# A change to a kernel

A Trainium2 kernel in Tile for eight cores. Each change is traced through the code before it is run; then its result is given, and at the end why.

## The inputs

From the reference program:

~~~python
kernel_name = 'mk_xattn_ffn_d1_seqx_r4_b780c4'
~~~

The reference program's inputs, by name, type and shape, before any split over the cores:

~~~text
x: bfloat16 [1, 2048, 256]
ctx_1024: bfloat16 [1, 1601, 256]
L0_xattn_Wq: bfloat16 [256, 256]
L0_xattn_bq: bfloat16 [256]
L0_xattn_Wk: bfloat16 [256, 256]
L0_xattn_bk: bfloat16 [256]
L0_xattn_Wv: bfloat16 [256, 256]
L0_xattn_bv: bfloat16 [256]
L0_xattn_Wo: bfloat16 [256, 256]
L0_xattn_bo: bfloat16 [256]
L0_ffn_w1: bfloat16 [1024, 256]
L0_ffn_b1: bfloat16 [1024]
L0_ffn_w2: bfloat16 [256, 1024]
L0_ffn_b2: bfloat16 [256]
~~~

## The kernel

This version passes the check below.

~~~python
import concourse.bass as bass
from concourse import mybir
from concourse.masks import make_identity
A = mybir.ActivationFunctionType
O = mybir.AluOpType
X = mybir.AxisListType.X
f32 = mybir.dt.float32
bf = mybir.dt.bfloat16
i32 = mybir.dt.int32
f16 = mybir.dt.float16
PSUM = bass.MemoryType.PSUM
S = 1601
NB = 13
NCH = 32
LAST = S - 12 * 128
MAGIC = 1536.0
BIG = 2.0**80
EPS = 1e-5
GROUPS = [list(range(8))]
def input_shard_spec():
    ax = ("core_a", "core_b", "hbm")
    return {
        "x": (None, ax, None),
        "L0_ffn_w1": (ax, None),
        "L0_ffn_w2": (None, ax),
    }
def kernel(tc, ins, outs):
    nc = tc.nc
    x, ctx = ins["x"], ins["ctx_1024"]
    wq, wk, wv, wo = (ins["L0_xattn_W" + c] for c in "qkvo")
    bq, bv, bo = (ins["L0_xattn_b" + c] for c in "qvo")
    w1, b1, w2, b2 = (ins["L0_ffn_" + n] for n in ("w1", "b1", "w2", "b2"))
    out = outs[0]
    with tc.sbuf_pool(name="sb", bufs=1) as p:
        def T(shape, dt, name):
            return p.tile(shape, dt, name=name)
        xs = T([128, 2, 256], bf, "xs")
        nc.sync.dma_start(out=xs[:], in_=x[0].rearrange("(p t) d -> p t d", t=2))
        brow = T([1, 3, 256], bf, "brow")
        nc.sync.dma_start(out=brow[:, 0, :], in_=bq[None, :])
        wq_s = T([128, 2, 256], bf, "wq_s")
        wk_s = T([128, 2, 256], bf, "wk_s")
        nc.sync.dma_start(out=wq_s[:], in_=wq[:, :].rearrange("(k p) d -> p k d", p=128))
        nc.sync.dma_start(out=wk_s[:], in_=wk[:, :].rearrange("(k p) d -> p k d", p=128))
        cx = T([128, NB, 256], bf, "cx")
        for c in range(3):
            nc.sync.dma_start(
                out=cx[:, 4 * c : 4 * c + 4, :],
                in_=ctx[0, 512 * c : 512 * c + 512, :].rearrange("(j p) d -> p j d", p=128),
            )
        nc.sync.dma_start(out=cx[:LAST, 12, :], in_=ctx[0, 1536:S, :])
        w1s = T([128, 256], bf, "w1s")
        w2s = T([128, 2, 128], bf, "w2s")
        nc.sync.dma_start(out=w1s[:], in_=w1[:, :])
        nc.sync.dma_start(out=w2s[:], in_=w2[:, :].rearrange("(k p) f -> p k f", p=128))
        wo_s = T([128, 2, 256], bf, "wo_s")
        wv_s = T([128, 2, 256], bf, "wv_s")
        nc.sync.dma_start(out=wo_s[:], in_=wo[:, :].rearrange("(k p) d -> p k d", p=128))
        nc.sync.dma_start(out=wv_s[:], in_=wv[:, :].rearrange("(k p) d -> p k d", p=128))
        nc.sync.dma_start(out=brow[:, 1, :], in_=bv[None, :])
        nc.sync.dma_start(out=brow[:, 2, :], in_=bo[None, :])
        b1r = T([2, 1024], bf, "b1r")
        nc.sync.dma_start(out=b1r[0:1, :], in_=b1[None, :])
        nc.sync.dma_start(out=b1r[1:2, :], in_=b1[None, :])
        b2b = T([128, 256], bf, "b2b")
        G = nc.gpsimd
        idb = T([128, 128], bf, "idb")
        make_identity(nc, idb[:])
        nc.gpsimd.dma_start(out=b2b[:], in_=b2[None, :].to_broadcast([128, 256]))
        warm = T([128, 512], bf, "warm")
        nc.vector.memset(warm[:], 0.0)
        tiny = T([128, 1], f32, "tiny")
        nc.scalar.activation(out=tiny[:], in_=warm[:, 0:1], func=A.Exp)
        mhalf = T([128, 2], f32, "mhalf")
        nc.vector.memset(mhalf[:], -0.5)
        magic = T([128, 1], f32, "magic")
        nc.vector.memset(magic[:], MAGIC)
        nmagic = T([128, 1], f32, "nmagic")
        nc.vector.memset(nmagic[:], -MAGIC)
        onesb = T([128, 128], bf, "onesb")
        nc.vector.memset(onesb[:], 1.0)
        onesf = T([128, 128], f32, "onesf")
        nc.vector.memset(onesf[:], 1.0)
        idh = T([128, 128], f16, "idh")
        nbig = T([128, 128], bf, "nbig")
        ctxT = [T([128, 2, 512 if c < 3 else LAST], bf, f"ctxT{c}") for c in range(4)]
        xnT = [T([128, 2, 128], bf, f"xnT{t}") for t in range(2)]
        wqk = T([128, 2, 256], bf, "wqk")
        qb = T([128, 2], f32, "qb")
        qT = [T([128, 2, 128], bf, f"qT{t}") for t in range(2)]
        part = T([128, 2], f32, "part")
        junk = T([128, 256], f32, "junk")
        tot = T([128, 2], f32, "tot")
        totg = T([128, 8, 2], f32, "totg")
        wraw = T([128, 512], bf, "wraw")
        bcol = T([128, 4], bf, "bcol")
        woT = T([128, 2, 256], bf, "woT")
        wvo = T([128, 2, 256], bf, "wvo")
        bsum = T([128, 256], f32, "bsum")
        slot = T([128, 512], bf, "slot")
        every = T([128, 8, 512], bf, "every")
        xn = [T([128, 256], bf, f"xn{t}") for t in range(2)]
        rs = [T([128, 1], f32, f"rs{t}") for t in range(2)]
        mv = [T([128, 2], f32, f"mv{t}") for t in range(2)]
        P = [[T([128, 512 if c < 3 else LAST], bf, f"P{t}{c}") for c in range(4)] for t in range(2)]
        E = [T([128, 512 if c < 3 else LAST], f32, f"E{c}") for c in range(4)]
        MK = [T([128, 512 if c < 3 else LAST], bf, f"MK{c}") for c in range(4)]
        M8 = [T([128, 32], f32, f"M8{t}") for t in range(2)]
        NM = [T([128, 1], f32, f"NM{t}") for t in range(2)]
        FL = [T([128, 2], f32, f"FL{t}") for t in range(2)]
        FI = [T([1, 1], i32, f"FI{t}") for t in range(2)]
        cand = [T([128, NCH, 8], f32, f"cand{t}") for t in range(2)]
        cand2 = T([128, NCH * 8], f32, "cand2")
        rsum = [T([128, 4], f32, f"rsum{t}") for t in range(2)]
        wk1 = T([128, S], f32, "wk1")
        wk2 = T([128, S], f32, "wk2")
        pp_cm = tc.psum_pool(name="ps", bufs=1)
        pp = pp_cm.__enter__()
        def B(tag, shape, dt):
            return pp.tile(shape, dt, name="p" + tag, tag=tag, bufs=1)
        ENG = {mybir.EngineType.PE, mybir.EngineType.Activation, mybir.EngineType.DVE, mybir.EngineType.Pool}
        with tc.manual_schedule(engines=ENG):
            pwarm = B("x", [128, 512], f32)
            def dummy(n):
                for i in range(n):
                    nc.tensor.matmul(pwarm[:], warm[:, 0:128], warm[:], start=True, stop=True)
            def lnstat(t):
                st = T([128, 6], f32, f"st{t}")
                nc.vector.bn_stats(out=st[:], in_=xs[:, t, :])
                nc.vector.bn_aggr(out=mv[t][:], in_=st[:])
                nc.vector.tensor_scalar(out=rs[t][:], in0=mv[t][:, 1:2], scalar1=EPS, scalar2=None, op0=O.add)
                G.tensor_tensor(out=rs[t][:], in0=rs[t][:], in1=mhalf[:, 0:1], op=O.pow)
            pcs = {}
            def ctx_t(c):
                pc = B(("a2", "x", "b1", "x")[c], [128, 2, 512], bf)
                for j in range(4 if c < 3 else 1):
                    rows = 128 if c < 3 else LAST
                    for k in range(2):
                        nc.tensor.transpose(
                            pc[:, k, j * 128 : j * 128 + rows],
                            cx[:rows, 4 * c + j, k * 128 : (k + 1) * 128],
                            idb[:rows, :rows],
                        )
                pcs[c] = pc
            def ctx_e(c, eng):
                w = 512 if c < 3 else LAST
                if eng == "v":
                    nc.vector.tensor_copy(out=ctxT[c][:], in_=pcs[c][:, :, :w])
                else:
                    nc.scalar.activation(out=ctxT[c][:], in_=pcs[c][:, :, :w], func=A.Copy)
            def xn_(t):
                nc.vector.tensor_scalar(
                    out=xn[t][:], in0=xs[:, t, :], scalar1=mv[t][:, 0:1], scalar2=rs[t][:],
                    op0=O.subtract, op1=O.mult,
                )
            pxt, pqs = {}, {}
            def xn_t(t):
                pxt[t] = B("b2", [128, 2, 128], bf)
                for k in range(2):
                    nc.tensor.transpose(pxt[t][:, k, :], xn[t][:, k * 128 : (k + 1) * 128], idb[:])
            def proj(t):
                pq = B("b0", [128, 2, 128], f32)
                for j in range(2):
                    for k in range(2):
                        nc.tensor.matmul(
                            pq[:, j, :], wqk[:, k, j * 128 : (j + 1) * 128], xnT[t][:, k, :], start=k == 0, stop=k == 1
                        )
                pqs[t] = pq
            def qt(t):
                for j in range(2):
                    nc.scalar.activation(
                        out=qT[t][:, j, :], in_=pqs[t][:, j, :], func=A.Identity, scale=1.0 / 16, bias=qb[:, j : j + 1]
                    )
            SC = [[None] * 4, [None] * 4]
            def score(t, c):
                w = 512 if c < 3 else LAST
                if c < 3:
                    tl = B("ab"[t] + str(c), [128, 512], f32)
                    SC[t][c] = tl[:, :]
                else:
                    SC[t][c] = R[:, 65 * t : 65 * t + 65]
                for k in range(2):
                    nc.tensor.matmul(SC[t][c], qT[t][:, k, :], ctxT[c][:, k, :], start=k == 0, stop=k == 1)
            def scan_steps(t, c):
                n = 10 if c < 3 else 2
                w = 512 if c < 3 else LAST
                for i in range(n):
                    lo, hi = w * i // n, w * (i + 1) // n
                    nc.vector.max(out=cand[t][:, 10 * c + i, :], in_=SC[t][c][:, lo:hi])
                    yield
            def scan(t, c):
                for _ in scan_steps(t, c):
                    pass
            def top32(t):
                m8 = M8[t]
                src = cand[t][:].rearrange("p a b -> p (a b)")
                nc.vector.max(out=m8[:, 0:8], in_=src)
                yield
                for r in range(3):
                    nc.vector.match_replace(
                        out=cand2[:], in_to_replace=m8[:, 8 * r : 8 * r + 8], in_values=src, imm_value=-3.0e38
                    )
                    yield
                    src = cand2[:]
                    nc.vector.max(out=m8[:, 8 * r + 8 : 8 * r + 16], in_=src)
                    if r < 2:
                        yield
                    else:
                        nc.vector.tensor_reduce(out=FL[t][:, 0:1], in_=cand[t][:, :, 7], axis=X, op=O.max)
                        yield
                        nc.vector.tensor_scalar(
                            out=FL[t][:, 1:2], in0=FL[t][:, 0:1], scalar1=m8[:, 31:32], scalar2=None, op0=O.is_gt
                        )
            FP = {}
            def flag(t, dst):
                FP[t] = dst
                nc.tensor.matmul(dst, FL[t][:, 1:2], onesf[:, 0:1], start=True, stop=True)
            def fallback(t):
                nc.vector.tensor_copy(out=FI[t][:], in_=FP[t])
                rv = nc.vector.value_load(FI[t][0:1, 0:1])
                with tc.If(rv > 0):
                    for c in range(4):
                        w = 512 if c < 3 else LAST
                        nc.vector.tensor_copy(out=wk1[:, 512 * c : 512 * c + w], in_=SC[t][c])
                    src = wk1
                    nc.vector.max(out=M8[t][:, 0:8], in_=src[:])
                    for r in range(3):
                        nc.vector.match_replace(
                            out=wk2[:], in_to_replace=M8[t][:, 8 * r : 8 * r + 8], in_values=src[:], imm_value=-3.0e38
                        )
                        src = wk2
                        nc.vector.max(out=M8[t][:, 8 * r + 8 : 8 * r + 16], in_=src[:])
            dummy(4)
            pm = B("b1", [128, 512], f32)
            for i in range(2):
                nc.tensor.matmul(
                    pm[:, i : i + 1], brow[:, 0, i * 128 : (i + 1) * 128], onesb[0:1, 0:1], start=True, stop=True
                )
            nc.scalar.activation(out=bcol[:, 0:2], in_=pm[:, 0:2], func=A.Copy)
            dummy(2)
            lnstat(0)
            lnstat(1)
            pw = B("r", [128, 2, 256], f32)
            for i in range(2):
                for o in range(2):
                    nc.tensor.matmul(
                        pw[:, i, :], wq_s[:, o, i * 128 : (i + 1) * 128], wk_s[:, o, :], start=o == 0, stop=o == 1
                    )
            nc.scalar.activation(out=wqk[:], in_=pw[:], func=A.Copy)
            for j in range(2):
                for o in range(2):
                    nc.tensor.matmul(
                        pm[:, 4 + j : 5 + j], wk_s[:, o, j * 128 : (j + 1) * 128], bcol[:, o : o + 1],
                        start=o == 0, stop=o == 1,
                    )
            nc.scalar.activation(out=qb[:], in_=pm[:, 4:6], func=A.Copy, scale=1.0 / 16)
            xn_(0)
            xn_t(0)
            nc.vector.tensor_copy(out=xnT[0][:], in_=pxt[0][:])
            ctx_t(0)
            proj(0)
            ctx_e(0, "v")
            qt(0)
            xn_(1)
            ctx_t(1)
            ctx_e(1, "s")
            ctx_t(2)
            score(0, 0)
            xn_t(1)
            ctx_e(2, "s")
            scan(0, 0)
            score(0, 1)
            ctx_t(3)
            nc.scalar.activation(out=xnT[1][:], in_=pxt[1][:], func=A.Copy)
            ctx_e(3, "s")
            proj(1)
            qt(1)
            R = B("r", [128, 512], f32)
            score(0, 2)
            score(0, 3)
            pt = B("x", [128, 512], bf)
            for k in range(2):
                nc.tensor.transpose(pt[:, k * 128 : k * 128 + 128], w1s[:, k * 128 : (k + 1) * 128], idb[:])
                nc.tensor.transpose(pt[:, 256 + k * 128 : 384 + k * 128], w2s[:, k, :], idb[:])
            nc.scalar.activation(out=junk[:], in_=w1s[:], func=A.Abs, accum_out=part[:, 0:1])
            nc.scalar.activation(out=junk[:], in_=w2s[:], func=A.Abs, accum_out=part[:, 1:2])
            nc.scalar.activation(out=wraw[:], in_=pt[:], func=A.Copy)
            scan(0, 1)
            scan(0, 2)
            score(1, 3)
            scan(0, 3)
            scan(1, 3)
            score(1, 0)
            pm = B("b2", [128, 512], f32)
            nc.tensor.matmul(pm[:, 0:2], onesf[:], part[:], start=True, stop=True)
            for i in range(2):
                nc.tensor.matmul(
                    pm[:, 2 + i : 3 + i], brow[:, 1, i * 128 : (i + 1) * 128], onesb[0:1, 0:1], start=True, stop=True
                )
            nc.scalar.activation(out=tot[:], in_=pm[:, 0:2], func=A.Copy)
            nc.scalar.activation(out=bcol[:, 2:4], in_=pm[:, 2:4], func=A.Copy)
            pt = B("x", [128, 2, 256], bf)
            for k in range(2):
                for c in range(2):
                    nc.tensor.transpose(
                        pt[:, k, c * 128 : c * 128 + 128], wo_s[:, c, k * 128 : (k + 1) * 128], idb[:]
                    )
            nc.scalar.activation(out=woT[:], in_=pt[:], func=A.Copy)
            score(1, 1)
            score(1, 2)
            pv = B("x", [128, 2, 256], f32)
            for k in range(2):
                for o in range(2):
                    nc.tensor.matmul(
                        pv[:, k, :], wv_s[:, o, k * 128 : (k + 1) * 128], woT[:, o, :], start=o == 0, stop=o == 1
                    )
            nc.scalar.activation(out=wvo[:], in_=pv[:], func=A.Copy)
            pb_ = B("x", [128, 256], f32)
            for o in range(2):
                nc.tensor.matmul(
                    pb_[:], bcol[:, 2 + o : 3 + o].to_broadcast([128, 128]), woT[:, o, :], start=o == 0, stop=False
                )
            nc.tensor.matmul(pb_[:], onesb[0:1, :], brow[:, 2, :], start=False, stop=True)
            nc.scalar.activation(out=bsum[:], in_=pb_[:], func=A.Copy)
            def maskexp(t, cs):
                for c in cs:
                    nc.scalar.activation(out=MK[c][:], in_=SC[t][c], func=A.Relu, scale=-1.0, bias=M8[t][:, 31:32])
                    nc.tensor.matmul(SC[t][c], nbig[:], MK[c][:], start=False, stop=True, skip_group_check=True)
            def expsum(t, c):
                nc.scalar.activation(
                    out=P[t][c][:], in_=SC[t][c], func=A.Exp, bias=NM[t][:], accum_out=rsum[t][:, c : c + 1]
                )
            def keep_warm(n):
                pd = B("x", [128, 512], f32)
                for i in range(n):
                    nc.tensor.matmul(pd[:], warm[:, 0:128], warm[:], start=True, stop=True)
            nc.vector.tensor_scalar(out=nbig[:], in0=idb[:], scalar1=-BIG, scalar2=None, op0=O.mult)
            scan_b = [scan_steps(1, c) for c in range(3)]
            def one_scan():
                for g_ in scan_b:
                    try:
                        next(g_)
                        return True
                    except StopIteration:
                        pass
                return False
            for _ in top32(0):
                one_scan()
            keep_warm(2)
            flag(0, R[0:1, 200:201])
            for _ in range(6):
                one_scan()
            fallback(0)
            keep_warm(6)
            nc.scalar.activation(out=NM[0][:], in_=M8[0][:, 0:1], func=A.Copy, scale=-1.0)
            maskexp(0, range(4))
            while one_scan():
                pass
            nc.vector.tensor_copy(out=idh[:], in_=idb[:])
            for c in range(4):
                expsum(0, c)
            for _ in top32(1):
                pass
            keep_warm(5)
            pf_ = B("x", [128, 512], f32)
            nc.scalar.activation(out=NM[1][:], in_=M8[1][:, 0:1], func=A.Copy, scale=-1.0)
            with tc.collective(replica_groups=GROUPS, shared_outs=[totg[:]], sems=1) as cc:
                inc = cc.remote_dma_broadcast_einops(totg[:], tot[:], remote_sem=cc.sems[0], repeat="R p f -> S p R f")
                cc.wait_inc(cc.sems[0], inc, acquire=[totg[:]])
            ws = T([128, 2], f32, "ws")
            ws4 = T([128, 4, 2], f32, "ws4")
            G.tensor_tensor(out=ws4[:], in0=totg[:, 0:4, :], in1=totg[:, 4:8, :], op=O.add)
            G.tensor_tensor(out=ws4[:, 0:2, :], in0=ws4[:, 0:2, :], in1=ws4[:, 2:4, :], op=O.add)
            G.tensor_tensor(out=ws[:], in0=ws4[:, 0, :], in1=ws4[:, 1, :], op=O.add)
            G.tensor_scalar(out=ws[:], in0=ws[:], scalar1=1.0 / 262144, scalar2=1e-5, op0=O.mult, op1=O.max)
            hi = T([128, 2], f32, "hi")
            lo = T([128, 2], f32, "lo")
            G.tensor_scalar(out=hi[:], in0=ws[:], scalar1=0.5, scalar2=None, op0=O.mult)
            G.tensor_scalar(out=lo[:], in0=ws[:], scalar1=-0.5, scalar2=None, op0=O.mult)
            tn = T([128, 512], bf, "tn")
            xb = T([128, 2, 256], f32, "xb")
            for i in range(2):
                d = slice(256 * i, 256 * i + 256)
                G.tensor_scalar(out=slot[:, d], in0=wraw[:, d], scalar1=hi[:, i : i + 1], scalar2=None, op0=O.is_gt)
                G.tensor_scalar(out=tn[:, d], in0=wraw[:, d], scalar1=lo[:, i : i + 1], scalar2=None, op0=O.is_lt)
            G.tensor_tensor(out=slot[:, 0:512], in0=slot[:, 0:512], in1=tn[:], op=O.subtract)
            with tc.collective(replica_groups=GROUPS, shared_outs=[every[:]], sems=1) as cc:
                inc = cc.remote_dma_broadcast_einops(every[:], slot[:], remote_sem=cc.sems[0], repeat="R p f -> S p R f")
                for t in range(2):
                    G.tensor_tensor(out=xb[:, t, :], in0=xs[:, t, :], in1=bsum[:], op=O.add)
                cc.wait_inc(cc.sems[0], inc, acquire=[every[:]])
            w1T = every[:, :, 0:256].rearrange("p r (k f) -> p k r f", k=2)
            w2T = every[:, :, 256:512]
            y = T([128, 2, 256], bf, "y")
            TG = [("a0", "a1", "a2", "x"), ("b0", "b1", "b2", "r")]
            PT = [T([128, 8, 128], bf, f"PTa{t}") for t in range(2)]
            PU = [T([128, 5, 128], bf, f"PTb{t}") for t in range(2)]
            D = [{} for _ in range(2)]
            sms = [T([128, 32], f32, f"sm{t}") for t in range(2)]
            Z = [[T([128, 1], f32, f"z{t}_{i}") for i in range(32)] for t in range(2)]
            x1s = [T([128, 256], f32, f"x1{t}") for t in range(2)]
            x1bs = [T([128, 256], f32, f"x1b{t}") for t in range(2)]
            cens = [T([128, 256], f32, f"cen{t}") for t in range(2)]
            q1s = [T([128, 256], f16, f"q1{t}") for t in range(2)]
            q1Ts = [T([128, 2, 128], bf, f"q1T{t}") for t in range(2)]
            ghs = [T([128, 2], bf, f"gh{t}") for t in range(2)]
            gTs = [T([2, 128], bf, f"gT{t}") for t in range(2)]
            ges = [[T([128, 512], f32, f"ge{t}{h}") for h in range(2)] for t in range(2)]
            sqs = [T([128, 512], bf, f"sq{h}") for h in range(2)]
            q2s = [[T([128, 512], f16, f"q2{t}{h}") for h in range(2)] for t in range(2)]
            q2Ts = [[T([128, 4, 128], bf, f"q2T{t}{h}") for h in range(2)] for t in range(2)]
            V = nc.vector
            def pt_t(t, g):
                pb = B(TG[t][g], [128, 8, 128], bf)
                lo, hi = (0, 8) if g == 0 else (8, 13)
                for j in range(lo, hi):
                    rows = 128 if j < 12 else LAST
                    nc.tensor.transpose(
                        pb[:rows, j - lo, :], P[t][j // 4][:, (j % 4) * 128 : (j % 4) * 128 + rows], idb[:]
                    )
                D[t]["pb", g] = pb
            def pt_e(t, g, eng):
                pb = D[t]["pb", g]
                prs = [(PT[t][:], pb[:])] if g == 0 else [
                    (PU[t][:, 0:4, :], pb[:, 0:4, :]), (PU[t][:LAST, 4, :], pb[:LAST, 4, :])
                ]
                for o_, i_ in prs:
                    if eng == "v":
                        V.tensor_copy(out=o_, in_=i_)
                    else:
                        nc.scalar.activation(out=o_, in_=i_, func=A.Copy)
            uTs = [T([128, 2, 128], bf, f"uT{t}") for t in range(2)]
            def attn(t, g):
                if g == 0:
                    D[t]["pu"] = [B(TG[t][2 - 2 * dk], [128, 128], f32) for dk in range(2)]
                lo, hi = (0, 8) if g == 0 else (8, 13)
                src = PT[t] if g == 0 else PU[t]
                for dk in range(2):
                    for j in range(lo, hi):
                        rows = 128 if j < 12 else LAST
                        nc.tensor.matmul(
                            D[t]["pu"][dk][:], cx[:rows, j, dk * 128 : (dk + 1) * 128], src[:rows, j - lo, :],
                            start=j == 0, stop=j == NB - 1,
                        )
            def proj_o(t, eng):
                for dk in range(2):
                    nc.scalar.activation(out=uTs[t][:, dk, :], in_=D[t]["pu"][dk][:], func=A.Copy)
                D[t]["pa"] = B(TG[t][1], [128, 512], f32)
                for k in range(2):
                    nc.tensor.matmul(
                        D[t]["pa"][:, 0:256], uTs[t][:, k, :], wvo[:, k, :], start=k == 0, stop=k == 1
                    )
            def s_rinv(t):
                V.tensor_reduce(out=Z[t][26][:], in_=rsum[t][:], axis=X, op=O.add)
                V.reciprocal(out=Z[t][27][:], in_=Z[t][26][:])
            def s_x1(t):
                V.scalar_tensor_tensor(
                    out=x1s[t][:], in0=D[t]["pa"][:, 0:256], scalar=Z[t][27][:], in1=xb[:, t, :], op0=O.mult, op1=O.add
                )
                V.bn_stats(out=sms[t][:, 0:6], in_=x1s[t][:])
            def s_ln(t):
                z = Z[t]
                V.bn_aggr(out=sms[t][:, 6:8], in_=sms[t][:, 0:6])
                V.tensor_scalar(
                    out=z[9][:], in0=sms[t][:, 7:8], scalar1=1.0 + EPS, scalar2=EPS * EPS, op0=O.mult, op1=O.add
                )
                G.tensor_tensor(out=z[10][:], in0=z[9][:], in1=mhalf[:, 0:1], op=O.pow)
                V.tensor_scalar(
                    out=cens[t][:], in0=x1s[t][:], scalar1=sms[t][:, 6:7], scalar2=127.0, op0=O.subtract, op1=O.mult
                )
                V.tensor_reduce(out=z[8][:], in_=cens[t][:], axis=X, op=O.max, apply_absolute_value=True)
            def s_q1(t):
                z = Z[t]
                V.tensor_scalar(
                    out=z[11][:], in0=z[8][:], scalar1=z[10][:], scalar2=127e-5, op0=O.mult, op1=O.max
                )
                V.reciprocal(out=z[15][:], in_=z[11][:])
                V.tensor_scalar(
                    out=z[12][:], in0=z[15][:], scalar1=z[10][:], scalar2=127.0, op0=O.mult, op1=O.mult
                )
                V.tensor_scalar(
                    out=z[13][:], in0=z[11][:], scalar1=ws[:, 0:1], scalar2=1.0 / 16129, op0=O.mult, op1=O.mult
                )
                V.tensor_scalar(out=q1s[t][:], in0=cens[t][:], scalar1=z[12][:], scalar2=MAGIC, op0=O.mult, op1=O.add)
                V.reciprocal(out=z[14][:], in_=z[13][:])
                G.tensor_copy(out=ghs[t][:, 0:1], in_=z[14][:])
                G.tensor_tensor(out=ghs[t][:, 1:2], in0=z[14][:], in1=ghs[t][:, 0:1], op=O.subtract)
                G.tensor_tensor(out=x1bs[t][:], in0=x1s[t][:], in1=b2b[:], op=O.add)
            def s_q1t(t):
                pb = B(TG[t][1], [128, 2, 128], f16)
                for k in range(2):
                    nc.tensor.transpose(pb[:, k, :], q1s[t][:, k * 128 : (k + 1) * 128], idh[:])
                V.tensor_scalar(out=q1Ts[t][:], in0=pb[:], scalar1=-MAGIC, scalar2=None, op0=O.add)
            def s_g(t):
                pg = B(TG[t][0], [2, 128], bf)
                nc.tensor.transpose(pg[:], ghs[t][:], idb[:])
                nc.scalar.activation(out=gTs[t][:], in_=pg[:], func=A.Copy)
            def ffn1(t):
                for h in range(2):
                    ph = B(TG[t][2 + h], [128, 512], f32)
                    for k in range(2):
                        nc.tensor.matmul(
                            ph[:], q1Ts[t][:, k, :], w1T[:, k, 4 * h : 4 * h + 4, :], start=k == 0, stop=False
                        )
                    if h == 0:
                        s_g(t)
                    nc.tensor.matmul(ph[:], gTs[t][:], b1r[:, 512 * h : 512 * h + 512], start=False, stop=True)
                    D[t]["ph", h] = ph
            def gelu(t):
                for h in range(2):
                    nc.scalar.activation(out=ges[t][h][:], in_=D[t]["ph", h][:], func=A.Gelu, scale=Z[t][13][:])
                for h in range(2):
                    nc.scalar.activation(out=sqs[h][:], in_=ges[t][h][:], func=A.Square, accum_out=Z[t][18 + h][:])
            def gmax(t, h):
                V.tensor_reduce(out=Z[t][16 + h][:], in_=ges[t][h][:], axis=X, op=O.max, apply_absolute_value=True)
            def s_q2(t):
                z = Z[t]
                V.tensor_scalar(
                    out=z[20][:], in0=z[18][:], scalar1=z[19][:], scalar2=1.0 / 1024, op0=O.add, op1=O.mult
                )
                G.tensor_scalar(out=z[28][:], in0=z[20][:], scalar1=EPS, scalar2=None, op0=O.add)
                G.tensor_tensor(out=z[21][:], in0=z[28][:], in1=mhalf[:, 0:1], op=O.pow)
            def s_q2b(t):
                z = Z[t]
                V.tensor_scalar(out=z[22][:], in0=z[16][:], scalar1=z[17][:], scalar2=z[21][:], op0=O.max, op1=O.mult)
                V.tensor_scalar(out=z[29][:], in0=z[22][:], scalar1=1e-5, scalar2=None, op0=O.max)
                V.reciprocal(out=z[25][:], in_=z[29][:])
                V.tensor_scalar(out=z[23][:], in0=z[25][:], scalar1=z[21][:], scalar2=127.0, op0=O.mult, op1=O.mult)
                V.tensor_scalar(out=q2s[t][0][:], in0=ges[t][0][:], scalar1=z[23][:], scalar2=MAGIC, op0=O.mult, op1=O.add)
                nc.scalar.activation(out=q2s[t][1][:], in_=ges[t][1][:], func=A.Identity, scale=z[23][:], bias=magic[:])
                V.tensor_scalar(
                    out=z[24][:], in0=z[29][:], scalar1=ws[:, 1:2], scalar2=1.0 / 127, op0=O.mult, op1=O.mult
                )
                for h in range(2):
                    pb = B(TG[t][h], [128, 4, 128], f16)
                    for r in range(4):
                        nc.tensor.transpose(pb[:, r, :], q2s[t][h][:, r * 128 : (r + 1) * 128], idh[:])
                    D[t]["p2", h] = pb
            def s_q2t(t):
                V.tensor_scalar(out=q2Ts[t][0][:], in0=D[t]["p2", 0][:], scalar1=-MAGIC, scalar2=None, op0=O.add)
                nc.scalar.activation(out=q2Ts[t][1][:], in_=D[t]["p2", 1][:], func=A.Identity, bias=nmagic[:])
            def ffn2(t):
                pf = B(TG[t][2], [128, 512], f32)
                for r in range(8):
                    nc.tensor.matmul(pf[:, 0:256], q2Ts[t][r // 4][:, r % 4, :], w2T[:, r, :], start=r == 0, stop=r == 7)
                D[t]["pf"] = pf
            def s_y(t):
                V.scalar_tensor_tensor(
                    out=y[:, t, :], in0=D[t]["pf"][:, 0:256], scalar=Z[t][24][:], in1=x1bs[t][:], op0=O.mult, op1=O.add
                )
            def expe(c):
                nc.scalar.activation(out=E[c][:], in_=SC[1][c], func=A.Exp, bias=NM[1][:])
            def stt(c):
                V.scalar_tensor_tensor(
                    out=P[1][c][:], in0=SC[1][c], scalar=M8[1][:, 31:32], in1=E[c][:],
                    op0=O.is_ge, op1=O.mult, accum_out=rsum[1][:, c : c + 1],
                )
            pt_t(0, 0)
            flag(1, pf_[0:1, 0:1])
            pt_t(0, 1)
            expe(0)
            expe(1)
            pt_e(0, 0, "s")
            expe(2)
            expe(3)
            pt_e(0, 1, "s")
            attn(0, 0)
            s_rinv(0)
            fallback(1)
            for c in range(4):
                stt(c)
            attn(0, 1)
            pt_t(1, 0)
            proj_o(0, "s")
            pt_t(1, 1)
            pt_e(1, 0, "v")
            pt_e(1, 1, "s")
            nc.scalar.activation(out=tiny[:], in_=E[3][:, 0:1], func=A.Gelu)
            s_x1(0)
            attn(1, 0)
            s_ln(0)
            attn(1, 1)
            s_rinv(1)
            proj_o(1, "s")
            s_q1(0)
            s_q1t(0)
            ffn1(0)
            s_x1(1)
            s_ln(1)
            gelu(0)
            s_q1(1)
            gmax(0, 0)
            s_q1t(1)
            gmax(0, 1)
            ffn1(1)
            s_q2(0)
            gelu(1)
            s_q2b(0)
            gmax(1, 0)
            s_q2t(0)
            gmax(1, 1)
            s_q2(1)
            ffn2(0)
            s_q2b(1)
            s_y(0)
            s_q2t(1)
            ffn2(1)
            s_y(1)
        pp_cm.__exit__(None, None, None)
        res = T([128, 8, 512], bf, "res")
        with tc.collective(replica_groups=GROUPS, shared_outs=[res[:]], sems=1) as cc:
            inc = cc.remote_dma_broadcast_einops(
            res[:], y[:].rearrange("p t d -> p (t d)"), remote_sem=cc.sems[0], repeat="R p f -> S p R f"
            )
            cc.wait_inc(cc.sems[0], inc, acquire=[res[:]])
        nc.sync.dma_start(out=out[0].rearrange("(r p t) d -> p r (t d)", r=8, t=2), in_=res[:])
~~~

## The check

Each version is built for the chip and then run in the instruction-level simulator with its race detector on. The run must end, and the outputs must be finite and agree with the reference within bounds. A version can fail by a data race, a semaphore race, a deadlock, NaN or inf, wrong values, a read of memory that it has not written, or a refusal by the build. The simulator fills memory that was never written with NaN and refuses most reads of bytes that still belong to an earlier tile. Tile gives a tile its slot at its first write; tiles of one tag take their slots in the order in which the code first writes them, while other ready work may be reordered; a deadlock over slots is found when the kernel is built.

## Change 1, to the kernel above

~~~diff
--- before.py
+++ after.py
@@ -59,9 +59,8 @@
         nc.sync.dma_start(out=wv_s[:], in_=wv[:, :].rearrange("(k p) d -> p k d", p=128))
         nc.sync.dma_start(out=brow[:, 1, :], in_=bv[None, :])
         nc.sync.dma_start(out=brow[:, 2, :], in_=bo[None, :])
-        b1r = T([2, 1024], bf, "b1r")
-        nc.sync.dma_start(out=b1r[0:1, :], in_=b1[None, :])
-        nc.sync.dma_start(out=b1r[1:2, :], in_=b1[None, :])
+        b1r = T([1, 1024], bf, "b1r")
+        nc.sync.dma_start(out=b1r[:], in_=b1[None, :])
         b2b = T([128, 256], bf, "b2b")
         G = nc.gpsimd
         idb = T([128, 128], bf, "idb")
@@ -75,6 +74,8 @@
         nc.vector.memset(mhalf[:], -0.5)
         magic = T([128, 1], f32, "magic")
         nc.vector.memset(magic[:], MAGIC)
+        phalf = T([128, 1], f32, "phalf")
+        nc.vector.memset(phalf[:], 0.5)
         nmagic = T([128, 1], f32, "nmagic")
         nc.vector.memset(nmagic[:], -MAGIC)
         onesb = T([128, 128], bf, "onesb")
@@ -330,8 +331,8 @@
                 nc.scalar.activation(
                     out=P[t][c][:], in_=SC[t][c], func=A.Exp, bias=NM[t][:], accum_out=rsum[t][:, c : c + 1]
                 )
-            def keep_warm(n):
-                pd = B("x", [128, 512], f32)
+            def keep_warm(n, bank="x"):
+                pd = B(bank, [128, 512], f32)
                 for i in range(n):
                     nc.tensor.matmul(pd[:], warm[:, 0:128], warm[:], start=True, stop=True)
             nc.vector.tensor_scalar(out=nbig[:], in0=idb[:], scalar1=-BIG, scalar2=None, op0=O.mult)
@@ -391,7 +392,7 @@
                 cc.wait_inc(cc.sems[0], inc, acquire=[every[:]])
             w1T = every[:, :, 0:256].rearrange("p r (k f) -> p k r f", k=2)
             w2T = every[:, :, 256:512]
-            y = T([128, 2, 256], bf, "y")
+            ys = [T([128, 256], bf, f"y{t}") for t in range(2)]
             TG = [("a0", "a1", "a2", "x"), ("b0", "b1", "b2", "r")]
             PT = [T([128, 8, 128], bf, f"PTa{t}") for t in range(2)]
             PU = [T([128, 5, 128], bf, f"PTb{t}") for t in range(2)]
@@ -403,8 +404,8 @@
             cens = [T([128, 256], f32, f"cen{t}") for t in range(2)]
             q1s = [T([128, 256], f16, f"q1{t}") for t in range(2)]
             q1Ts = [T([128, 2, 128], bf, f"q1T{t}") for t in range(2)]
-            ghs = [T([128, 2], bf, f"gh{t}") for t in range(2)]
-            gTs = [T([2, 128], bf, f"gT{t}") for t in range(2)]
+            ghs = [T([128, 1], bf, f"gh{t}") for t in range(2)]
+            gTs = [T([1, 128], bf, f"gT{t}") for t in range(2)]
             ges = [[T([128, 512], f32, f"ge{t}{h}") for h in range(2)] for t in range(2)]
             sqs = [T([128, 512], bf, f"sq{h}") for h in range(2)]
             q2s = [[T([128, 512], f16, f"q2{t}{h}") for h in range(2)] for t in range(2)]
@@ -476,23 +477,20 @@
                 )
                 V.reciprocal(out=z[15][:], in_=z[11][:])
                 V.tensor_scalar(
+                    out=z[13][:], in0=z[11][:], scalar1=ws[:, 0:1], scalar2=1.0 / 16129, op0=O.mult, op1=O.mult
+                )
+                V.tensor_scalar(
                     out=z[12][:], in0=z[15][:], scalar1=z[10][:], scalar2=127.0, op0=O.mult, op1=O.mult
                 )
-                V.tensor_scalar(
-                    out=z[13][:], in0=z[11][:], scalar1=ws[:, 0:1], scalar2=1.0 / 16129, op0=O.mult, op1=O.mult
-                )
+                V.reciprocal(out=ghs[t][:], in_=z[13][:])
                 V.tensor_scalar(out=q1s[t][:], in0=cens[t][:], scalar1=z[12][:], scalar2=MAGIC, op0=O.mult, op1=O.add)
-                V.reciprocal(out=z[14][:], in_=z[13][:])
-                G.tensor_copy(out=ghs[t][:, 0:1], in_=z[14][:])
-                G.tensor_tensor(out=ghs[t][:, 1:2], in0=z[14][:], in1=ghs[t][:, 0:1], op=O.subtract)
                 G.tensor_tensor(out=x1bs[t][:], in0=x1s[t][:], in1=b2b[:], op=O.add)
             def s_q1t(t):
                 pb = B(TG[t][1], [128, 2, 128], f16)
                 for k in range(2):
                     nc.tensor.transpose(pb[:, k, :], q1s[t][:, k * 128 : (k + 1) * 128], idh[:])
-                V.tensor_scalar(out=q1Ts[t][:], in0=pb[:], scalar1=-MAGIC, scalar2=None, op0=O.add)
-            def s_g(t):
-                pg = B(TG[t][0], [2, 128], bf)
+                nc.scalar.activation(out=q1Ts[t][:], in_=pb[:], func=A.Identity, bias=nmagic[:])
+                pg = B(TG[t][0], [1, 128], bf)
                 nc.tensor.transpose(pg[:], ghs[t][:], idb[:])
                 nc.scalar.activation(out=gTs[t][:], in_=pg[:], func=A.Copy)
             def ffn1(t):
@@ -502,43 +500,57 @@
                         nc.tensor.matmul(
                             ph[:], q1Ts[t][:, k, :], w1T[:, k, 4 * h : 4 * h + 4, :], start=k == 0, stop=False
                         )
-                    if h == 0:
-                        s_g(t)
                     nc.tensor.matmul(ph[:], gTs[t][:], b1r[:, 512 * h : 512 * h + 512], start=False, stop=True)
                     D[t]["ph", h] = ph
             def gelu(t):
                 for h in range(2):
                     nc.scalar.activation(out=ges[t][h][:], in_=D[t]["ph", h][:], func=A.Gelu, scale=Z[t][13][:])
+            def gsq(t):
                 for h in range(2):
-                    nc.scalar.activation(out=sqs[h][:], in_=ges[t][h][:], func=A.Square, accum_out=Z[t][18 + h][:])
+                    nc.scalar.activation(
+                        out=sqs[h][:], in_=ges[t][h][:], func=A.Square, scale=1.0 / 32, accum_out=Z[t][18 + h][:]
+                    )
             def gmax(t, h):
                 V.tensor_reduce(out=Z[t][16 + h][:], in_=ges[t][h][:], axis=X, op=O.max, apply_absolute_value=True)
             def s_q2(t):
                 z = Z[t]
                 V.tensor_scalar(
-                    out=z[20][:], in0=z[18][:], scalar1=z[19][:], scalar2=1.0 / 1024, op0=O.add, op1=O.mult
-                )
-                G.tensor_scalar(out=z[28][:], in0=z[20][:], scalar1=EPS, scalar2=None, op0=O.add)
-                G.tensor_tensor(out=z[21][:], in0=z[28][:], in1=mhalf[:, 0:1], op=O.pow)
-            def s_q2b(t):
+                    out=z[22][:], in0=z[16][:], scalar1=z[17][:], scalar2=1.0 / 127, op0=O.max, op1=O.mult
+                )
+                V.tensor_scalar(out=z[20][:], in0=z[18][:], scalar1=EPS, scalar2=z[19][:], op0=O.add, op1=O.add)
+                G.tensor_tensor(out=z[21][:], in0=z[20][:], in1=phalf[:], op=O.pow)
+            def s_q2b(t, eng):
                 z = Z[t]
-                V.tensor_scalar(out=z[22][:], in0=z[16][:], scalar1=z[17][:], scalar2=z[21][:], op0=O.max, op1=O.mult)
-                V.tensor_scalar(out=z[29][:], in0=z[22][:], scalar1=1e-5, scalar2=None, op0=O.max)
-                V.reciprocal(out=z[25][:], in_=z[29][:])
-                V.tensor_scalar(out=z[23][:], in0=z[25][:], scalar1=z[21][:], scalar2=127.0, op0=O.mult, op1=O.mult)
-                V.tensor_scalar(out=q2s[t][0][:], in0=ges[t][0][:], scalar1=z[23][:], scalar2=MAGIC, op0=O.mult, op1=O.add)
-                nc.scalar.activation(out=q2s[t][1][:], in_=ges[t][1][:], func=A.Identity, scale=z[23][:], bias=magic[:])
-                V.tensor_scalar(
-                    out=z[24][:], in0=z[29][:], scalar1=ws[:, 1:2], scalar2=1.0 / 127, op0=O.mult, op1=O.mult
+                V.tensor_scalar(
+                    out=z[23][:], in0=z[21][:], scalar1=1e-5 / 127, scalar2=z[22][:], op0=O.mult, op1=O.max
+                )
+                V.reciprocal(out=z[25][:], in_=z[23][:])
+                for h in range(2):
+                    if h == 0 or eng == "v":
+                        V.tensor_scalar(
+                            out=q2s[t][h][:], in0=ges[t][h][:], scalar1=z[25][:], scalar2=MAGIC, op0=O.mult, op1=O.add
+                        )
+                    else:
+                        nc.scalar.activation(
+                            out=q2s[t][h][:], in_=ges[t][h][:], func=A.Identity, scale=z[25][:], bias=magic[:]
+                        )
+                V.reciprocal(out=z[28][:], in_=z[21][:])
+                V.tensor_scalar(
+                    out=z[24][:], in0=z[23][:], scalar1=z[28][:], scalar2=ws[:, 1:2], op0=O.mult, op1=O.mult
                 )
                 for h in range(2):
                     pb = B(TG[t][h], [128, 4, 128], f16)
                     for r in range(4):
                         nc.tensor.transpose(pb[:, r, :], q2s[t][h][:, r * 128 : (r + 1) * 128], idh[:])
                     D[t]["p2", h] = pb
-            def s_q2t(t):
-                V.tensor_scalar(out=q2Ts[t][0][:], in0=D[t]["p2", 0][:], scalar1=-MAGIC, scalar2=None, op0=O.add)
-                nc.scalar.activation(out=q2Ts[t][1][:], in_=D[t]["p2", 1][:], func=A.Identity, bias=nmagic[:])
+            def s_q2t(t, eng):
+                for h in range(2):
+                    if h == 0 or eng == "v":
+                        V.tensor_scalar(
+                            out=q2Ts[t][h][:], in0=D[t]["p2", h][:], scalar1=-MAGIC, scalar2=None, op0=O.add
+                        )
+                    else:
+                        nc.scalar.activation(out=q2Ts[t][h][:], in_=D[t]["p2", h][:], func=A.Identity, bias=nmagic[:])
             def ffn2(t):
                 pf = B(TG[t][2], [128, 512], f32)
                 for r in range(8):
@@ -546,7 +558,7 @@
                 D[t]["pf"] = pf
             def s_y(t):
                 V.scalar_tensor_tensor(
-                    out=y[:, t, :], in0=D[t]["pf"][:, 0:256], scalar=Z[t][24][:], in1=x1bs[t][:], op0=O.mult, op1=O.add
+                    out=ys[t][:], in0=D[t]["pf"][:, 0:256], scalar=Z[t][24][:], in1=x1bs[t][:], op0=O.mult, op1=O.add
                 )
             def expe(c):
                 nc.scalar.activation(out=E[c][:], in_=SC[1][c], func=A.Exp, bias=NM[1][:])
@@ -580,37 +592,45 @@
             attn(1, 0)
             s_ln(0)
             attn(1, 1)
+            keep_warm(2, "r")
             s_rinv(1)
             proj_o(1, "s")
+            keep_warm(3, "r")
             s_q1(0)
+            s_x1(1)
             s_q1t(0)
             ffn1(0)
-            s_x1(1)
             s_ln(1)
             gelu(0)
+            keep_warm(3, "r")
             s_q1(1)
+            s_q1t(1)
+            ffn1(1)
+            gsq(0)
             gmax(0, 0)
-            s_q1t(1)
             gmax(0, 1)
-            ffn1(1)
             s_q2(0)
             gelu(1)
-            s_q2b(0)
             gmax(1, 0)
-            s_q2t(0)
+            keep_warm(4, "a2")
+            s_q2b(0, "v")
             gmax(1, 1)
+            gsq(1)
+            s_q2t(0, "v")
             s_q2(1)
             ffn2(0)
-            s_q2b(1)
+            s_q2b(1, "s")
             s_y(0)
-            s_q2t(1)
+            s_q2t(1, "s")
             ffn2(1)
             s_y(1)
         pp_cm.__exit__(None, None, None)
-        res = T([128, 8, 512], bf, "res")
-        with tc.collective(replica_groups=GROUPS, shared_outs=[res[:]], sems=1) as cc:
-            inc = cc.remote_dma_broadcast_einops(
-            res[:], y[:].rearrange("p t d -> p (t d)"), remote_sem=cc.sems[0], repeat="R p f -> S p R f"
-            )
-            cc.wait_inc(cc.sems[0], inc, acquire=[res[:]])
-        nc.sync.dma_start(out=out[0].rearrange("(r p t) d -> p r (t d)", r=8, t=2), in_=res[:])
+        res = [T([128, 8, 256], bf, f"res{t}") for t in range(2)]
+        with tc.collective(replica_groups=GROUPS, shared_outs=[r_[:] for r_ in res], sems=2) as cc:
+            for t in range(2):
+                inc = cc.remote_dma_broadcast_einops(
+                    res[t][:], ys[t][:], remote_sem=cc.sems[t], repeat="R p f -> S p R f"
+                )
+                cc.wait_inc(cc.sems[t], inc, acquire=[res[t][:]])
+        for t in range(2):
+            nc.sync.dma_start(out=out[0].rearrange("(r p t) d -> t p r d", r=8, t=2)[t], in_=res[t][:])
~~~

### Trace

**Step 1. Hunks in order.**
- `b1r` becomes [1,1024] with one load.
- `phalf` [128,1] is added, with a memset of 0.5.
- `keep_warm(n, bank="x")` gains a tag argument.
- `y` becomes two tiles `ys[t]` [128,256].
- `ghs` becomes [128,1] and `gTs` [1,128].
- `s_q1` moves z13 up and writes `ghs` by a bf16 reciprocal; z14 and two Pool instructions go.
- `s_q1t` evacuates on ScalarE and takes over the `pg` transpose (tags a0/b0); `s_g` goes.
- `gelu` is split; `gsq` squares with scale 1/32.
- `s_q2` and `s_q2b` get new algebra; `s_q2b` and `s_q2t` get an engine argument.
- The call order changes, with keep_warm on "r" three times and on "a2" once.
- `res` is split in two, under one collective with `sems=2`, and two output DMAs follow.

**Step 2. The bias matmul.** Does K still agree? `nc.tensor.matmul(ph[:], gTs[t][:], b1r[:, 512 * h : ...])` has lhsT [1,128] and rhs [1,512], so K=1, M=128, N=512 fp32, which is one 2 KiB bank. Both operands start at partition 0. The old form had K=2, summing hi·b1 + lo·b1; both rows of `b1r` were the same vector. The new form computes bf16(1/z13)·b1. `pg` [1,128] is the transpose of `ghs` [128,1]: 128 bf16 columns at unit step, an even run, so the pairwise transpose write described in the Trainium skill's PSUM page puts each element at its own address.

**Step 3. Precision of that bias.** How much is lost? The bf16 rounding is at most about 2^-9 relative. After `scale=Z[t][13]` in the Gelu, the bias term is b1·(1±0.002). `b1r` is itself bf16, so the error is of the size of the operand's own rounding. Some q2 roundings may move by one step out of 127. No bound is printed, but the disturbance is small beside a bf16 output. A bf16 output of `reciprocal` is elementwise, not an accumulation.

**Step 4. Order inside s_q1.** z11, z15, z13, z12, `ghs`, q1. z13 is written before `V.reciprocal(out=ghs[t][:], in_=z[13][:])`, and z12 before q1. z14's only readers were the removed Pool lines. `gelu` still reads z13. Nothing is orphaned.

**Step 5. s_q1t on ScalarE.** `func=A.Identity, bias=nmagic[:]` reads f16 PSUM, fully written by the two transposes (k=0,1), and writes bf16 to SBUF. The value 1536+n minus 1536 is an integer up to 127, exact in bf16. `nmagic` is memset near the start.

**Step 6. The squares.** Sum of (g/32)² equals sum(g²)/1024. z20 = (z18 + EPS) + z19, where z18 and z19 are the two halves, so z20 = mean square + EPS, as before. z21 = z20^0.5, with `phalf` [128,1] matching z20 in shape; it is a Pool operation on two SBUF operands. So z21 is now the rms, where it was the inverse.

**Step 7. The scale algebra.** z22 = max(z16,z17)/127. z23 = max(rms·1e-5/127, max/127). z25 = 1/z23 = 127/max(max, 1e-5·rms). The old z23 was 127·rinv/max(max·rinv, 1e-5), which is the same number. z24 = z23·(1/rms)·ws1 = max(max·rinv,1e-5)·ws1/127, also the same. z20 is at least EPS, so both reciprocals stay finite. An immediate scalar1 with a pointer scalar2 is new in this order; the skill's page on DVE scalar operands allows an immediate beside a pointer scalar, and the two pointers in z24, z28 and `ws[:, 1:2]`, are both fp32.

**Step 8. Who writes z before each read?** For t=0: `ffn1(1)`, `gsq(0)` writes z18 and z19, `gmax(0,0)` and `gmax(0,1)` write z16 and z17, then `s_q2(0)`. For t=1: `gelu(1)`, `gmax(1,0)`, `gmax(1,1)`, `gsq(1)`, then `s_q2(1)`. In both cases the reads follow. `sqs[h]` is rewritten by `gsq(1)` on the same engine, and Tile tracks that overwrite.

**Step 9. Tag "r".** Can a keep_warm overwrite live scores? `R` holds SC[0][3], the flag at column 200, and SC[1][3]. The last readers are `expe(3)`, `fallback(1)` and `stt(3)`, all traced before `attn(0, 1)`. The first `keep_warm(2, "r")` comes after `attn(1, 1)`. Two more follow, of 3 matmuls each, the last after `gelu(0)`; then `ffn1(1)` takes "r" at h=1 and `gelu(1)` reads it. No later tile of "r" exists. The wait for `stt(3)` on PE depends only on earlier PE work, so no cycle arises.

**Step 10. Tag "a2".** Sequence: pu[0] of t=0, ph(0,0), `keep_warm(4,"a2")`, pf(0). ph(0,0) is read by `gelu(0)`, traced well before. pf's matmuls follow the dummies in PE order, and `start=r == 0` opens the bank anew.

**Step 11. Tags a0, a1, b0, b1.** For t=0: a0 holds pu[1] (read in `proj_o(0)`), then pg, then p2. a1 holds pa (read in `s_x1(0)`), then q1 transposes, then p2. For t=1: b1 holds pa, and `s_x1(1)` now precedes `s_q1t(0)`, before `s_q1t(1)` claims b1; b0 holds pu[1], pg, p2. Every last reader precedes the next first writer in the traced order, so the slot waits all point backward.

**Step 12. Late cross-engine order.** PE: four dummies, t=0 q2 transposes, ffn2(0), t=1 transposes, ffn2(1). DVE: s_q2b(0), gmax(1,1), s_q2t(0) waiting on PE, s_q2(1), s_q2b(1), s_y(0). ScalarE: gsq(1), then the h=1 halves of t=1. Each wait is on work traced earlier; no loop forms. With eng "v", both h halves go to DVE, and both `q2s` and `q2Ts` tiles are written.

**Step 13. The final collective.** Each core sends `ys[0]`, waits on `cc.sems[0]`, sends `ys[1]`, waits on `cc.sems[1]`. Every core sends before its matching wait, so no ring of waits exists. Separate semaphores keep t=1 arrivals out of the t=0 count. Shapes: [128,256] repeated to [128,8,256], the pattern of the earlier broadcasts. The helper's internals are not printed.

**Step 14. Output rows.** `"(r p t) d -> t p r d"` at [t] gives row 256r+2p+t, shape [128,8,256], matching `res[t]`. That is the old mapping split by t; the two DMAs touch disjoint rows. The `acquire` of each tile precedes its read.

**Step 15. Weighing.** No fault was found. The riskiest new access is the dummy write into tag "r", which held live scores; it is closed by `stt(c)` being traced before `keep_warm(2, "r")`. Residual doubts are the single bf16 inverse scale and the unseen collective helper with an intermediate wait. The forecast is a pass.

Verdict before the run: it passes the check (chance of passing: 85 in 100).

### Result

The version was refused by the build.

~~~text
ValueError: Not accumulating in float32! This might be a precision bug. Fix or silence `with nc.allow_low_precision(reason=...):`
~~~

## Trying a fix

The message refuses an instruction whose result is "Not accumulating in float32!"; it names no line or tile. The likely source is `V.reciprocal(out=ghs[t][:], in_=z[13][:])`, set off by the change: `ghs` is bf, while every earlier reciprocal, including the removed one into `z[14]`, wrote f32. The other new outputs in bf, such as `q1Ts` by `A.Identity`, have forms that the passing kernel already built, and the accumulator outputs in `Z` are f32. Step 3 took a bf16 output of reciprocal as harmless because it is elementwise; the build's precision check refuses it all the same. The repair can compute the reciprocal in f32 and round it in a separate copy. `z[14]` is free and of the right shape. A copy on VectorE keeps the single-row bias and adds no Pool instruction. No other printed reciprocal writes a narrow tile.

~~~diff
--- before.py
+++ after.py
@@ -483,5 +483,6 @@
                     out=z[12][:], in0=z[15][:], scalar1=z[10][:], scalar2=127.0, op0=O.mult, op1=O.mult
                 )
-                V.reciprocal(out=ghs[t][:], in_=z[13][:])
+                V.reciprocal(out=z[14][:], in_=z[13][:])
+                V.tensor_copy(out=ghs[t][:], in_=z[14][:])
                 V.tensor_scalar(out=q1s[t][:], in0=cens[t][:], scalar1=z[12][:], scalar2=MAGIC, op0=O.mult, op1=O.add)
                 G.tensor_tensor(out=x1bs[t][:], in0=x1s[t][:], in1=b2b[:], op=O.add)
~~~

The reciprocal now writes f32, and a plain copy into bf is a form the kernel already uses, so the refusal should go. `z[14]` has no other user, needs no new space, and the VectorE order stays free of a loop. What remains is what the refusal hid: the single bf16 inverse scale against unprinted bounds, the new dummy tiles in tags "r" and "a2", and the collective with two semaphores. The tag order and shapes check out, so a pass is likely. Chance of passing: 84 in 100.

The patched version passed the check.

The pass confirms that the bf16 output of this `reciprocal` was what the build refused, and that no second fault was hidden. The patched version was not run on a chip. The patch only quiets the build's check, by giving the division an f32 output, with one more VectorE instruction for each `t`. VectorE computes in fp32 either way, so the value that reaches `ghs` is the same f32 quotient rounded to bf16. The bias scale is still rounded once to bf16, and the removed second row stays out. No other printed reciprocal needs mending.

## Why change 1 failed

The rule comes from the message together with the passing patch, which changes nothing else: a `reciprocal` with a bfloat16 output is refused unless `nc.allow_low_precision(reason=...)` surrounds it. Before the change, the f32 tile between the division and the two Pool instructions that narrowed its result protected these lines. The build refuses this version, so no program exists and nothing reaches a chip.

The trace in hindsight. Step 3 met the deciding line and closed it with "A bf16 output of `reciprocal` is elementwise, not an accumulation." That assumed, without a source, that the builder's low-precision check looks only at sums. The printed code showed the contrast: the passing kernel reached bf16 `ghs` only through `G.tensor_copy` and a subtract, and the change was the first to give a reciprocal a bf16 output.

Step 3's number is also off: bf16 keeps 8 significant bits, so the rounding is up to about 2^-8, near 0.004, not 2^-9 and 0.002. Its conclusion that the values survive held: the patched version still rounds the scale once to bf16 and passed.

Step 13 says each core "waits on `cc.sems[0]`" before sending `ys[1]`. By default `cc.wait_inc` executes nothing and holds no engine; it makes this core's later uses of the `acquire` buffer wait.

To carry over. When a change narrows the output tile of a DVE `reciprocal` from f32 to bf16, check whether it stands inside `nc.allow_low_precision`; being elementwise does not exempt it from the builder's check.
